# Rework of the near/place preparation: PSUM scratch in place of SBUF mask and square buffers, Q remainders in PSUM, and the accumulator cleared in pieces during the Q projection

A Trainium2 kernel in raw Bass, reviewed for correctness before it was run.

## The reference

~~~python
import numpy as np
import jax
import jax.numpy as jnp
def _softmax(x, axis=-1):
    return jax.nn.softmax(x, axis=axis)
def _gelu(x):
    return jax.nn.gelu(x, approximate=True)
def _silu(x):
    return jax.nn.silu(x)
def _sigmoid(x):
    return jax.nn.sigmoid(x)
def _layernorm(x, axis=-1, eps=1e-05):
    m = jnp.mean(x, axis=axis, keepdims=True)
    v = jnp.var(x, axis=axis, keepdims=True)
    return (x - m) / jnp.sqrt(v + eps)
def _scatter_add(tgt, idx, src, axis=0):
    return tgt.at[idx].add(src)
def _segment_sum(src, seg, n):
    return jax.ops.segment_sum(src, seg, n)
kernel_name = 'mk_gnn_resnorm_d1_gnn_r8_db2771'
def setup_inputs(seed: int=0):
    np.random.seed(seed)
    _w = jnp.asarray
    def _rec_inputs():
        import jax
        import jax.numpy as jnp
        _gk = jax.random.key(seed)
        x = -0.000202 + 1 * jax.random.normal(jax.random.fold_in(_gk, 1), (6250, 128), jnp.float32)
        _s = jax.random.randint(jax.random.fold_in(_gk, 2), (100000,), 0, 6250, jnp.int32)
        _d = jax.random.randint(jax.random.fold_in(_gk, 3), (100000,), 0, 6250, jnp.int32)
        _loop = jnp.arange(6250, dtype=jnp.int32)
        src = jnp.concatenate([_s, _d, _loop])
        dst = jnp.concatenate([_d, _s, _loop])
        _o = jnp.argsort(dst, stable=True)
        src = src[_o]
        dst = dst[_o]
        edge_attr_128 = -6.47781e-05 + 0.999943 * jax.random.normal(jax.random.fold_in(_gk, 11), (206250, 128), jnp.float32)
        return (x, src, dst, edge_attr_128)
    x, src, dst, edge_attr_128 = _rec_inputs()
    def _L0_gnn_setup():
        import jax, jax.numpy as jnp
        import numpy as np
        N_NODES = 6250
        N_EDGES = 200000
        DIM_H = 128
        N_HEADS = 8
        OUT_DIM = DIM_H // N_HEADS
        key = jax.random.key(seed)
        ks = jax.random.split(key, 7)
        scale = 1.0 / np.sqrt(DIM_H)
        return {'h': jax.random.normal(ks[0], (N_NODES, DIM_H), dtype=jnp.float32), 'edge_attr': jax.random.normal(ks[1], (N_EDGES, DIM_H), dtype=jnp.float32), 'WQ': jax.random.normal(ks[2], (DIM_H, DIM_H), dtype=jnp.float32) * scale, 'WK': jax.random.normal(ks[3], (DIM_H, DIM_H), dtype=jnp.float32) * scale, 'WV': jax.random.normal(ks[4], (DIM_H, DIM_H), dtype=jnp.float32) * scale, 'WE': jax.random.normal(ks[5], (DIM_H, DIM_H), dtype=jnp.float32) * scale, 'edge_index': jax.random.randint(ks[6], (2, N_EDGES), 0, N_NODES, dtype=jnp.int64)}
    _L0_gnn_all = _L0_gnn_setup()
    _L0_gnn_in = {k: v for k, v in _L0_gnn_all.items() if k in ('WQ', 'WK', 'WV', 'WE')}
    del _L0_gnn_all
    return {'x': x, 'src': src, 'dst': dst, 'edge_attr_128': edge_attr_128, 'L0_gnn_WQ': _L0_gnn_in['WQ'], 'L0_gnn_WK': _L0_gnn_in['WK'], 'L0_gnn_WV': _L0_gnn_in['WV'], 'L0_gnn_WE': _L0_gnn_in['WE']}
def reference(x, src, dst, edge_attr_128, L0_gnn_WQ, L0_gnn_WK, L0_gnn_WV, L0_gnn_WE):
    import jax
    import jax.numpy as jnp
    def _L0_gnn_ref(h, edge_attr, WQ, WK, WV, WE, edge_index):
        import jax, jax.numpy as jnp
        import numpy as np
        N_NODES = 6250
        N_EDGES = 200000
        DIM_H = 128
        N_HEADS = 8
        OUT_DIM = DIM_H // N_HEADS
        N = h.shape[0]
        H, D = (N_HEADS, OUT_DIM)
        Qh = (h @ WQ).reshape(N, H, D)
        Kh = (h @ WK).reshape(N, H, D)
        Vh = (h @ WV).reshape(N, H, D)
        Eh = (edge_attr @ WE).reshape(-1, H, D)
        src, dst = (edge_index[0], edge_index[1])
        inv_sqrt_d = 1.0 / np.sqrt(D).astype(np.float32)
        score = jnp.einsum('ehd,ehd,ehd->eh', Kh[src], Qh[dst], Eh) * inv_sqrt_d
        score = jnp.exp(jnp.clip(score, -5.0, 5.0))
        msg = Vh[src] * score[:, :, None]
        wV = jax.ops.segment_sum(msg, dst, num_segments=N)
        Z = jax.ops.segment_sum(score, dst, num_segments=N)
        h_out = wV / (Z[:, :, None] + 1e-06)
        return h_out.reshape(N, H * D)
    edge_index = jnp.stack([src, dst])
    x = _layernorm(x + _L0_gnn_ref(x, edge_attr_128, L0_gnn_WQ, L0_gnn_WK, L0_gnn_WV, L0_gnn_WE, edge_index), axis=-1)
    return x
_drawn_inputs = setup_inputs
def setup_inputs(seed=0):
    import zlib
    import numpy as np
    out = dict(_drawn_inputs(seed))
    spreads = {}
    factors = {}
    for name, (base, spread) in spreads.items():
        noise = np.random.default_rng([zlib.crc32(name.encode()), seed]).standard_normal(out[name].shape)
        drawn = base * np.exp(spread * noise) if base else spread * noise
        out[name] = jnp.asarray(drawn.astype(out[name].dtype))
    for name, factor in factors.items():
        out[name] = (out[name] * factor).astype(out[name].dtype)
    return out
~~~

## The kernel before

This version passed the check below.

Parts that the change does not touch are left out, as marked.

~~~python
from contextlib import ExitStack
import concourse.bass as bass
from concourse import mybir
P = 128
F32 = mybir.dt.float32
BF16 = mybir.dt.bfloat16
I32 = mybir.dt.int32
U32 = mybir.dt.uint32
ALU = mybir.AluOpType
ACT = mybir.ActivationFunctionType
AX = mybir.AxisListType
HEADS = 8
TURN = 8
RINGS = 20
EARLY_GROUPS = 8
PROJECT_AT = (0, 1, 3, 4, 6, 7, 9, 10)
NEAR = 42
PARTS = 3
QROWS = 4
FEATS = 4
KV_STAGES = 4
Q_STAGES = 3
HOTS = 4
MSGS = 2
XBUFS = 4
ATTRS = 4
LAG = 5
BIG = 1.0e6
HALF_WINDOW, BASE, STRAYS, FIRST, OPEN = range(5)
COLUMN = (1, 0, 1)
REPEATED_EDGE = 1000.0
SCORE_LIMIT = 5.0
Z_EPS = 1e-6
LN_EPS = 1e-5
ROOT_GUESS = 0x5f3759df
NEWTON_STEPS = 3
def past(g, n):
    return g >= n if isinstance(g, int) else True
def graph_attention_layernorm(nc, x, src, dst, edge_attr, wq, wk, wv, we, out):
    n_nodes, dim = x.shape
    n_edges = src.shape[0]
    TILES = 4
    GROUP = TILES * P
    G = -(-n_edges // GROUP)
    REPEATED = G * GROUP - n_edges
    GC = -(-G // P)
    LAST_ROW = (G - 1) % P
    WIN = -(-n_nodes // P)
    LAST_NODES = n_nodes - (WIN - 1) * P
    DH = dim // HEADS
    MW = dim + HEADS
    SCALE = float(DH) ** -0.5
    assert dim == P and SCALE == 0.25
    CW = 4
    CH = -(-WIN // CW)
    HALF = P // 2
    B_LAST = G // TURN
    EARLY = B_LAST - LAG
    LATE = WIN - EARLY
    RES_WIN = -(-(WIN - 1) // TURN)
    STAGES = 10 + 3 * NEWTON_STEPS
    assert STAGES <= 3 * TURN and 0 < LATE <= TILES
    def chunk_windows(c):
        return min(CW, WIN - c * CW)
    CHX = CH + EARLY_GROUPS
    def products_of(c):
        return 2 * c - (c >= CH)
    def odd_copies(c):
        return c - (c >= CH)
    def edge0(g):
        return min(g * GROUP, n_edges - GROUP) if isinstance(g, int) else g * GROUP
    kv_table = nc.dram_tensor("kv_table", [n_nodes, 2 * dim], F32).ap()
    q_table = nc.dram_tensor("q_table", [n_nodes + 1, PARTS * dim], BF16).ap()
    q_rows = q_table.rearrange("n (k d) -> (n k) d", d=dim)
    near_table = nc.dram_tensor("near_table", [GC * P, 3, GROUP], BF16).ap()
    with ExitStack() as ctx:
        def sb(name, shape, dt=F32):
            return ctx.enter_context(nc.sbuf_tensor(name, shape, dt))
        def pb(name, shape):
            return ctx.enter_context(nc.psum_tensor(name, shape, F32))
        def sem(name):
            return ctx.enter_context(nc.semaphore(name))
# ... lines 83 to 104 left out
        w_q = sb("w_q", [P, dim])
        early_xT = sb("early_xT", [P, 2, GROUP])
        coef = sb("coef", [3, P], BF16)
        third = sb("third", [P, 1], I32)
        near_bias = sb("near_bias", [P, 1])
        int_cols = sb("int_cols", [P, GC, 2], I32)
        base_col = sb("base_col", [P, GC])
        place_cols = sb("place_cols", [P, GC, 3])
        one = sb("one", [P, 1])
        minus_one = sb("minus_one", [P, 1])
        cur = sb("cur", [P, 2, TILES])
        zinv = sb("zinv", [P, LATE, HEADS])
        window_y = sb("window_y", [P, 1, dim])
        stats = sb("stats", [P, LATE, 6])
        mean_var = sb("mean_var", [P, LATE, 2])
        var_eps = sb("var_eps", [P, LATE])
        newton = sb("newton", [P, LATE])
        rstd = sb("rstd", [P, LATE])
        late = sb("late", [1, 1])
        x_in = hot[:, 0:XBUFS, :, :]
        x_last = prod[:, 0:dim]
        q_rest = attrT[:, :, :]
        place_rows = hotT[0:3, :, :].rearrange("r s e -> r (s e)").bitcast(I32)[:, 0:G]
        stray_row = msg[0:1, 1, :, :].rearrange("p t m -> p (t m)")[:, 0:G]
        late_y = prod[:, 0:LATE * dim].rearrange("p (w d) -> p w d", d=dim)
        redo_cell = table[0:1, HALF_WINDOW, 0:1]
        x_res = xT[:, :].rearrange("p (w d) -> p w d", d=dim)
        rows = acc[:, :, :].rearrange("p w m -> p (w m)")
        dst_rows = rows[:, 0:GC * GROUP].bitcast(I32).rearrange("p (c e) -> p c e", c=GC)
        near = rows[:, GC * GROUP:2 * GC * GROUP].rearrange("p (c e) -> p c e", c=GC)
        main = rows[:, 2 * GC * GROUP:3 * GC * GROUP].rearrange("p (c e) -> p c e", c=GC)
        repeated = msg[:, 0, :, :].rearrange("p t m -> p (t m)")[:, 0:GROUP]
        SPARE = 7
        kv_stage = kv[:, RINGS - SPARE - KV_STAGES:RINGS - SPARE, :, :]
        assert EARLY_GROUPS <= RINGS - SPARE - KV_STAGES
        spare = kv[:, RINGS - SPARE:RINGS, :, :].rearrange("p s t d -> p (s t d)")
        square = spare[:, 0:GC * GROUP].rearrange("p (c e) -> p c e", c=GC)
        local_rows = spare[:, GC * GROUP:2 * GC * GROUP].rearrange("p (c e) -> p c e", c=GC)
        place_ints = spare[:, GC * GROUP:2 * GC * GROUP].bitcast(I32).rearrange("p (c e) -> p c e", c=GC)
        feat_rows = spare[:, 2 * GC * GROUP:GC * GROUP * 7 // 2].bitcast(BF16)\
            .rearrange("p (c f e) -> p c f e", c=GC, f=3)
        psT = pb("psT", [P, GROUP])
        psF = pb("psF", [P, GROUP])
        psE = pb("psE", [P, 2, GROUP])
        psQ = pb("psQ", [P, 2, GROUP])
        psW = pb("psW", [P, 2, GROUP])
        psX = [psT, psF]
        turn_bank = [psQ[:, 0, :], psQ[:, 1, :], psW[:, 0, :], psW[:, 1, :]]
        rows_zero = sem("rows_zero")
        x_zero = sem("x_zero")
# ... lines 155 to 157 left out
        first_ok = sem("first_ok")
        acc_zero = sem("acc_zero")
        dst_in = sem("dst_in")
        w_kv_in = sem("w_kv_in")
        w_in = sem("w_in")
        x_at = [sem(f"x_at{i}") for i in range(XBUFS)]
        bias_ok = sem("bias_ok")
        prep = sem("prep")
        near_ok = sem("near_ok")
        repeated_set = sem("repeated_set")
        repeated_ok = sem("repeated_ok")
        squared = sem("squared")
        feat_hi = sem("feat_hi")
        feat_lo = sem("feat_lo")
        near_stored = sem("near_stored")
        turned = sem("turned")
        unturned = sem("unturned")
        places_ok = sem("places_ok")
        places_in = sem("places_in")
        x_tr = sem("x_tr")
# ... lines 178 to 248 left out
        def _(sp):
            def load_x(c):
# ... lines 251 to 256 left out
                else:
                    sp.wait_ge(x_zero, 1)
                    sp.dma_start(x_last[0:LAST_NODES, :], x[(WIN - 1) * P:n_nodes, :]).then_inc(x_at[c % XBUFS], 16)
            def load_indices(b):
                first, n = max(b * TURN, 2), min(TURN, G - 1 - b * TURN) - (2 if b == 0 else 0)
# ... lines 262 to 295 left out
            for c in range(CH):
# ... lines 297 to 312 left out
                elif c == CH - 3:
                    for g in range(ATTRS):
                        load_attr(g)
            sp.wait_ge(feat_lo, 1)
            sp.dma_start(near_table.rearrange("(c p) f e -> p c f e", p=P), feat_rows).then_inc(near_stored, 16)
            for c in range(CH):
                if c == 3:
                    sp.wait_ge(places_ok, 1)
                    for row in range(3):
                        sp.dma_start(table[0:1, row, COLUMN[row]:COLUMN[row] + G], place_rows[row:row + 1, :])\
# ... lines 323 to 339 left out
            for i in range(Q_STAGES):
                sp.wait_ge(q_stored[i], 16 * len(range(i, CH, Q_STAGES)))
            for g in range(QROWS):
                load_near_q(g, bases[g])
            sp.wait_ge(x_pad, 1)
            sp.dma_start(x_res[0:LAST_NODES, WIN - 1, :], x[(WIN - 1) * P:n_nodes, :]).then_inc(x_res_in, 16)
            def load_group(g):
                nonlocal bases
# ... lines 348 to 384 left out
            with sp.If(sp.value_load(table[0:1, STRAYS, G:G + 1], min_val=0, max_val=G) > 0):
                with sp.Fori(0, G) as g:
                    nth = sp.value_load(table[0:1, STRAYS, bass.ds(g, 1)], min_val=0, max_val=G)
                    nth_next = sp.value_load(table[0:1, STRAYS, bass.ds(g + 1, 1)], min_val=0, max_val=G)
                    with sp.If(nth_next > nth):
                        first = sp.value_load(table[0:1, FIRST, bass.ds(g, 1)], min_val=0, max_val=n_edges - GROUP)
                        sp.wait_ge(s_added, nth * WIN + 1)
                        sp.sem_inc(stray_go, 1)
                        sp.dma_start(src_idx[:, 0, :], src[bass.ds(first, GROUP)]
# ... lines 394 to 399 left out
            sp.dma_start(out[EARLY * P:(WIN - 1) * P, :].rearrange("(w p) d -> p w d", p=P),
                         x_res[:, EARLY:WIN - 1, :]).then_inc(stored, 16)
            sp.dma_start(out[(WIN - 1) * P:n_nodes, :], x_res[0:LAST_NODES, WIN - 1, :]).then_inc(stored, 16)
            sp.wait_ge(stored, 16 * (EARLY + 2))
            with sp.If(sp.value_load(redo_cell, min_val=0, max_val=G) > 0):
# ... lines 405 to 411 left out
        def _(pool):
# ... lines 413 to 430 left out
            nc.gpsimd.iota(table[0:1, OPEN, B_LAST * TURN:G + 1], [[0, G + 1 - B_LAST * TURN]], base=2 * EARLY,
                           channel_multiplier=0).then_inc(first_ok, 1)
            nc.gpsimd.memset(repeated, 0.0).then_inc(repeated_set, 1)
            pool.wait_ge(repeated_set, 1)
            nc.gpsimd.affine_select(out=repeated.rearrange("p (t q) -> p t q", t=TILES),
# ... lines 436 to 439 left out
            def gather(g):
# ... lines 441 to 446 left out
                if g == EARLY_GROUPS:
                    for i in range(KV_STAGES):
                        pool.wait_ge(kv_stored[i], 16 * len(range(i, CH, KV_STAGES)))
                if g == G - 1:
                    pool.wait_ge(idx_end, 16)
                if g >= RINGS:
                    pool.wait_ge(msg_ok, g - RINGS + 1)
                if g == RINGS - SPARE:
                    pool.wait_ge(near_stored, 16)
                    pool.wait_ge(unturned, 1)
                for t in range(TILES):
                    if g < EARLY_GROUPS:
# ... lines 459 to 470 left out
            with pool.If(pool.value_load(table[0:1, STRAYS, G:G + 1], min_val=0, max_val=G) > 0):
                with pool.Fori(0, G) as g:
                    nth = pool.value_load(table[0:1, STRAYS, bass.ds(g, 1)], min_val=0, max_val=G)
                    nth_next = pool.value_load(table[0:1, STRAYS, bass.ds(g + 1, 1)], min_val=0, max_val=G)
                    with pool.If(nth_next > nth):
                        pool.wait_ge(s_idx, nth * 32 + 32)
                        pool.sem_inc(go, 1)
                        for t in range(TILES):
                            nc.gpsimd.indirect_dma_start(
                                out=kv[:, 0, t, :], out_offset=None, in_=kv_table,
                                in_offset=bass.IndirectOffsetOnAxis(ap=src_idx[:, 0, t:t + 1], axis=0))\
                                .then_inc(s_kv, 16)
                            nc.gpsimd.indirect_dma_start(
                                out=kv[:, 1, t, 0:PARTS * dim // 2].bitcast(BF16), out_offset=None, in_=q_table,
                                in_offset=bass.IndirectOffsetOnAxis(ap=dst_idx[:, t:t + 1], axis=0))\
                                .then_inc(s_kv, 16)
        @block.tensor
        def _(pe):
            pe.wait_ge(const_ready, 1)
            def turn_local():
                pe.wait_ge(prep, 9)
                for t in range(TILES):
                    for c in range(GC):
                        last = nc.tensor.transpose(turn_bank[t][:, c * P:(c + 1) * P],
                                                   local_rows[:, c, t * P:(t + 1) * P], ident[:, :])
                last.then_inc(turned, 1)
            def turn_columns():
                pe.wait_ge(prep, 12)
                for c in range(GC):
                    last = nc.tensor.matmul(psQ[0:3, 0, c * P:(c + 1) * P], place_cols[:, c, :], ident[:, :],
                                            start=True, stop=True)
                last.then_inc(turned, 1)
            def turn_nodes(c):
                if c < CH:
# ... lines 505 to 516 left out
            def kv_products(c):
# ... lines 518 to 521 left out
                for i in range(0, n, 2):
                    if c >= 1:
                        pe.wait_ge(kv_odd if i else kv_even, odd_copies(c) if i else c)
                    for j in range(i, min(i + 2, n)):
                        nodesT = xT[:, (c * CW + j) * P:(c * CW + j + 1) * P] if c < CH \
# ... lines 527 to 530 left out
            def q_products(c):
                if c >= 2:
                    pe.wait_ge(q_sub, c - 1)
                for i in range(chunk_windows(c)):
                    w = c * CW + i
                    last = nc.tensor.matmul(psW[:, c % 2, i * P:(i + 1) * P], xT[:, w * P:(w + 1) * P], w_q[:, :],
                                            start=True, stop=True)
                last.then_inc(q_mm, 1)
            for c in range(CH):
                turn_nodes(c)
                if c >= 1:
                    kv_products(c - 1)
            kv_products(CH - 1)
            turn_local()
            pe.wait_ge(unturned, 1)
            pe.wait_ge(w_in, 32)
            for c in range(CH):
                q_products(c)
                if c == 1:
                    turn_columns()
                if c in PROJECT_AT:
                    early = CH + PROJECT_AT.index(c)
                    turn_nodes(early)
                    if early > CH:
                        kv_products(early - 1)
            kv_products(CHX - 1)
            pe.wait_ge(places_ok, 1)
            pe.wait_ge(kv_even, CHX)
            pe.wait_ge(kv_odd, CHX - 1)
# ... lines 560 to 642 left out
        def _(act):
# ... lines 644 to 647 left out
            def copy_x(c):
# ... lines 649 to 652 left out
                else:
                    n = GROUP
                    to = early_xT[:, c % 2, :]
                    if c >= CH + 2:
                        act.wait_ge(kv_mm, products_of(c - 1))
                nc.scalar.activation(to, psX[c % 2][:, 0:n], ACT.Copy).then_inc(xT_ok, 1)
            def copy_turned():
                act.wait_ge(turned, 1)
                for t in range(TILES):
                    last = nc.scalar.activation(local[:, t, :], turn_bank[t][:, 0:G], ACT.Copy)
                last.then_inc(unturned, 1)
            def copy_kv(c):
                act.wait_ge(kv_mm, products_of(c) + 2)
                if KV_STAGES <= c < CH:
                    act.wait_ge(kv_stored[c % KV_STAGES], c // KV_STAGES * 16)
                to = kv_stage[:, c % KV_STAGES, 2:4, :] if c < CH else kv[:, c - CH, 2:4, :]
                nc.scalar.activation(to, psE[:, 1, :].rearrange("p (w d) -> p w d", w=2), ACT.Copy).then_inc(kv_odd, 1)
            def near_features(c):
                if c == 0:
                    act.wait_ge(near_ok, 1)
                nc.scalar.activation(feat_rows[:, c, 0, :], near[:, c, :], ACT.Copy, bias=-1.0)
                nc.scalar.activation(square[:, c, :], near[:, c, :], ACT.Square, bias=minus_one[:, 0:1])\
                    .then_inc(squared, 1)
            def square_high(c):
                act.wait_ge(squared, c + 1)
                nc.scalar.activation(feat_rows[:, c, 1, :], square[:, c, :], ACT.Copy).then_inc(feat_hi, 1)
            def q_view(c, part):
                return q_stage[:, c % Q_STAGES, 0:chunk_windows(c), part, :]
            def first_part(c):
                act.wait_ge(q_mm, c + 1)
                if c >= Q_STAGES:
                    act.wait_ge(q_stored[c % Q_STAGES], c // Q_STAGES * 16)
                n = chunk_windows(c)
                nc.scalar.activation(q_view(c, 0), psW[:, c % 2, 0:n * P].rearrange("p (w d) -> p w d", d=dim),
                                     ACT.Copy).then_inc(q_hi, 1)
            def second_part(c):
                act.wait_ge(q_sub, c + 1)
                n = chunk_windows(c)
                nc.scalar.activation(q_view(c, 1), q_rest[:, c % 2, 0:n * P].rearrange("p (w d) -> p w d", d=dim),
                                     ACT.Copy).then_inc(q_mid, 1)
            for c in range(CH):
                copy_x(c)
                if c >= 1:
                    copy_kv(c - 1)
                if 6 <= c < 6 + GC:
                    near_features(c - 6)
                if 7 <= c < 7 + GC:
                    square_high(c - 7)
            copy_turned()
            first_part(0)
            for c in range(CH):
                if c in PROJECT_AT:
                    early = CH + PROJECT_AT.index(c)
                    copy_x(early)
                    if early > CH:
                        copy_kv(early - 1)
                if c + 1 < CH:
# ... lines 710 to 712 left out
            def mark(g):
# ... lines 714 to 720 left out
                slot = hot[:, g % HOTS, :, :]
                nc.scalar.activation(slot, slot, ACT.Relu, scale=-1.0, bias=one[:, 0:1]).then_inc(hot_ok, 1)
            def copy_attr(g):
                act.wait_ge(attr_tr, g + 1)
                if g >= 2:
                    act.wait_ge(e_mm, g - 1)
                nc.scalar.activation(attrT[:, g % 2, :], psT[:, :], ACT.Copy).then_inc(attrT_ok, 1)
            def mark_near(g):
                act.wait_ge(feat_mm, g + 1)
                if g >= 2:
                    act.wait_ge(q_sel, g - 1)
                nc.scalar.activation(hotT[:, g % 2, :], psF[:, :], ACT.Relu, bias=near_bias[:, 0:1]).then_inc(hotT_ok, 1)
            def exponentials(g):
                act.wait_ge(clip, g + 1)
# ... lines 735 to 747 left out
            act.wait_ge(bias_ok, 3)
            act.wait_ge(unturned, 1)
            act.wait_ge(w_in, 32)
            act.wait_ge(q_lo, CH)
# ... lines 752 to 759 left out
            with act.If(act.value_load(table[0:1, STRAYS, G:G + 1], min_val=0, max_val=G) > 0):
                with act.Fori(0, G) as g:
                    nth = act.value_load(table[0:1, STRAYS, bass.ds(g, 1)], min_val=0, max_val=G)
                    nth_next = act.value_load(table[0:1, STRAYS, bass.ds(g + 1, 1)], min_val=0, max_val=G)
                    with act.If(nth_next > nth):
                        act.wait_ge(s_tr, nth + 1)
                        nc.scalar.activation(attrT[:, 0, :], psT[:, :], ACT.Copy).then_inc(s_attrT, 1)
                        act.wait_ge(s_clip, nth + 1)
                        nc.scalar.activation(msg[:, 0, :, dim:MW], clipped[:, :].rearrange("p (t h) -> p t h", h=HEADS),
                                             ACT.Exp, scale=SCALE).then_inc(s_exp, 1)
        @block.vector
        def _(dve):
            nc.vector.memset(dst_rows[:, GC - 1, :], 0).then_inc(rows_zero, 1)
            nc.vector.memset(x_last[LAST_NODES // 32 * 32:P, :], 0.0).then_inc(x_zero, 1)
            nc.vector.memset(one[:, :], 1.0)
            nc.vector.memset(minus_one[:, :], -1.0)
            dve.wait_ge(const_ready, 2)
            nc.vector.tensor_scalar(third[:, :], third[:, :], 7, None, ALU.logical_shift_right).then_inc(bias_ok, 1)
            dve.wait_ge(bias_ok, 1)
            nc.vector.scalar_tensor_tensor(near_bias[:, :], third[:, :], -1.0, third[:, :], ALU.mult, ALU.mult)\
                .then_inc(bias_ok, 1)
            dve.wait_ge(bias_ok, 2)
            nc.vector.tensor_scalar(near_bias[:, :], near_bias[:, :], 1.0, None, ALU.add).then_inc(bias_ok, 1)
            def copy_kv(c):
                n = 1 if c == CH - 1 else 2
                dve.wait_ge(kv_mm, products_of(c) + 1)
                if KV_STAGES <= c < CH:
                    dve.wait_ge(kv_stored[c % KV_STAGES], c // KV_STAGES * 16)
                to = kv_stage[:, c % KV_STAGES, 0:n, :] if c < CH else kv[:, c - CH, 0:2, :]
                nc.vector.tensor_copy(to, psE[:, 0, 0:n * 2 * dim].rearrange("p (w d) -> p w d", w=n))\
                    .then_inc(kv_even, 1)
            def q_view(c, part):
                return q_stage[:, c % Q_STAGES, 0:chunk_windows(c), part, :]
            def rest_view(c):
                return q_rest[:, c % 2, 0:chunk_windows(c) * P].rearrange("p (w d) -> p w d", d=dim)
            def after_first(c):
                dve.wait_ge(q_hi, c + 1)
                if c >= 2:
                    dve.wait_ge(q_lo, c - 1)
                full = psW[:, c % 2, 0:chunk_windows(c) * P].rearrange("p (w d) -> p w d", d=dim)
                nc.vector.tensor_tensor(rest_view(c), full, q_view(c, 0), ALU.subtract).then_inc(q_sub, 1)
            def third_part(c):
                dve.wait_ge(q_mid, c + 1)
                nc.vector.tensor_tensor(q_view(c, 2), rest_view(c), q_view(c, 1), ALU.subtract).then_inc(q_lo, 1)
            def by_tile(edges):
                return edges.rearrange("g (p t) -> g t p", t=TILES)
            def in_tiles(edges):
                return edges.rearrange("g (t p) -> g t p", t=TILES)
            def find_bases():
                dve.wait_ge(dst_in, 48)
                half_windows, bases = int_cols[:, :, HALF_WINDOW], int_cols[:, :, BASE]
                nc.vector.tensor_scalar(bases, dst_rows[:, :, 0], n_nodes - NEAR, None, ALU.min).then_inc(prep, 1)
                dve.wait_ge(prep, 1)
                nc.vector.tensor_scalar(half_windows, bases, 6, None, ALU.logical_shift_right)
                nc.vector.tensor_copy(base_col[:, :], bases).then_inc(prep, 1)
                dve.wait_ge(prep, 2)
                for c in range(GC):
                    last = nc.vector.tensor_scalar(in_tiles(near[:, c, :]), by_tile(dst_rows[:, c, :]),
                                                   base_col[:, c:c + 1], None, ALU.subtract)
                last.then_inc(prep, 1)
            def find_main(half):
                dve.wait_ge(prep, 3 + half)
                if half == 0:
                    nc.vector.tensor_scalar(main, near, 0.0, None, ALU.is_ge).then_inc(prep, 1)
                else:
                    nc.vector.scalar_tensor_tensor(main, near, float(NEAR - 1), main, ALU.is_le, ALU.mult)\
                        .then_inc(prep, 1)
            def keep_main():
                dve.wait_ge(prep, 5)
                nc.vector.scalar_tensor_tensor(near, near, 1.0, main, ALU.add, ALU.mult).then_inc(near_ok, 1)
            def find_places(half):
                if half == 0:
                    for c in range(GC):
                        last = nc.vector.tensor_scalar(in_tiles(place_ints[:, c, :]), by_tile(dst_rows[:, c, :]), P - 1,
                                                       None, ALU.bitwise_and)
                    last.then_inc(prep, 1)
                else:
                    dve.wait_ge(prep, 6)
                    nc.vector.tensor_scalar(local_rows, place_ints, 1.0, None, ALU.add).then_inc(prep, 1)
            def keep_places():
                dve.wait_ge(prep, 7)
                nc.vector.tensor_tensor(local_rows, local_rows, main, ALU.mult).then_inc(prep, 1)
                dve.wait_ge(repeated_ok, 1)
                dve.wait_ge(prep, 8)
                nc.vector.tensor_tensor(local_rows[:, GC - 1, :], local_rows[:, GC - 1, :], repeated, ALU.max)\
                    .then_inc(prep, 1)
            def place_groups():
                half_windows, bases = int_cols[:, :, HALF_WINDOW], int_cols[:, :, BASE]
                nc.vector.tensor_scalar(half_windows, half_windows, 2 * (WIN - 1), None, ALU.min)
                nc.vector.tensor_scalar(bases, bases, float(PARTS), None, ALU.mult)
                nc.vector.tensor_reduce(place_cols[:, :, STRAYS], main, AX.X, ALU.min).then_inc(prep, 1)
                dve.wait_ge(prep, 10)
                nc.vector.tensor_copy(place_cols[:, :, 0:STRAYS], int_cols[:, :, :])
                nc.vector.tensor_scalar(place_cols[:, :, STRAYS], place_cols[:, :, STRAYS], -1.0, 1.0, ALU.mult, ALU.add)\
                    .then_inc(prep, 2)
            def square_low(c):
                dve.wait_ge(feat_hi, c + 1)
                last = nc.vector.tensor_tensor(feat_rows[:, c, 2, :], square[:, c, :], feat_rows[:, c, 1, :],
                                               ALU.subtract)
                if c == GC - 1:
                    last.then_inc(feat_lo, 1)
            for c in range(CH):
                copy_kv(c)
                if c == 1:
                    find_bases()
                elif c == 2:
                    find_main(0)
                elif c == 3:
                    find_main(1)
                elif c == 4:
                    keep_main()
                elif c == 5:
                    find_places(0)
                elif c == 6:
                    find_places(1)
                elif c == 7:
                    keep_places()
                elif c == 8:
                    place_groups()
                if c >= CH - GC:
                    square_low(c - (CH - GC))
            after_first(0)
            for c in range(CH):
                if c + 1 < CH:
                    after_first(c + 1)
                third_part(c)
                if c == 1:
                    dve.wait_ge(turned, 2)
                    nc.vector.tensor_copy(place_rows[:, :], psQ[0:3, 0, 0:G]).then_inc(places_ok, 1)
                if c in PROJECT_AT[1:]:
                    copy_kv(CH + PROJECT_AT.index(c) - 1)
            copy_kv(CHX - 1)
            dve.wait_ge(q_mm, CH)
            nc.vector.memset(x_res[LAST_NODES // 32 * 32:P, WIN - 1, :], 0.0).then_inc(x_pad, 1)
            dve.wait_ge(unturned, 1)
            nc.vector.memset(acc[:, :, :], 0.0).then_inc(acc_zero, 1)
            def count_strays():
                flags = table[0:1, STRAYS, 1:G + 1]
                nc.vector.tensor_copy(stray_row, flags).then_inc(count, 1)
                dve.wait_ge(count, 1)
                nc.vector.tensor_tensor_scan(stray_row, stray_row, stray_row, 0.0, ALU.add, ALU.bypass)\
                    .then_inc(count, 1)
                nc.vector.memset(table[0:1, STRAYS, 0:1], 0)
                dve.wait_ge(count, 2)
                nc.vector.tensor_copy(flags, stray_row).then_inc(count, 1)
# ... lines 905 to 907 left out
                nc.vector.scalar_tensor_tensor(stray_row, table[0:1, OPEN, 1:G + 1], float(2 * EARLY), half_windows,
                                               ALU.min, ALU.is_gt).then_inc(count, 1)
                dve.wait_ge(count, 4)
                nc.vector.tensor_reduce(late[:, :], stray_row, AX.X, ALU.max).then_inc(count, 1)
                dve.wait_ge(count, 5)
                nc.vector.tensor_tensor(redo_cell, late[:, :], table[0:1, STRAYS, G:G + 1], ALU.max)\
                    .then_inc(table_ok, 1)
                dve.wait_ge(table_ok, 1)
            def scores(g, meanwhile):
# ... lines 917 to 924 left out
                nc.vector.tensor_tensor(tiles, kv[:, u, :, 0:dim],
                                        psE[:, g % 2, :].rearrange("p (t d) -> p t d", d=dim), ALU.mult).then_inc(ke, 1)
                meanwhile(0)
                dve.wait_ge(ke, g + 1)
                dve.wait_ge(q_sel, g + 1)
                nc.vector.tensor_tensor(prod[:, :], prod[:, :], psQ[:, g % 2, :], ALU.mult).then_inc(keq, 1)
                meanwhile(1)
                dve.wait_ge(keq, g + 1)
# ... lines 933 to 940 left out
                nc.vector.tensor_scalar(clipped[:, :], score[:, :], SCORE_LIMIT / SCALE, -SCORE_LIMIT / SCALE,
                                        ALU.min, ALU.max).then_inc(clip, 1)
            def messages(g):
                dve.wait_ge(exp_ok, g + 1)
                nc.vector.tensor_tensor(per_head(msg[:, g % MSGS, :, 0:dim]), per_head(kv[:, g % RINGS, :, dim:2 * dim]),
                                        exp_scores(g).unsqueeze(3).to_broadcast([P, TILES, HEADS, DH]),
                                        ALU.mult).then_inc(msg_ok, 1)
            def load_windows(g, n):
                half_windows = load_row(mybir.EngineType.DVE, HALF_WINDOW, g, n, 2 * (WIN - 1))
                return [((h + 1) // 2, h // 2) for h in half_windows]
            def add_sums(g, windows):
# ... lines 952 to 958 left out
                last.then_inc(added, 1)
            def finish(stage, w, n, rows, mark, before):
                windows = bass.ds(w, n)
                v, t, r = var_eps[:, 0:n], newton[:, 0:n], rstd[:, 0:n]
# ... lines 963 to 1001 left out
                last.then_inc(mark, 1)
            def step(g, windows, w=None):
                u = g % TURN
                def meanwhile(i):
                    if i == 0 and g >= 2:
                        add_sums(g - 2, windows)
                    if i == 1 and g >= 1:
                        messages(g - 1)
                    if w is not None and 3 * u + i < STAGES:
                        finish(3 * u + i, w, 1, window_y[:, :, :], finished, w * STAGES)
                scores(g, meanwhile)
            dve.wait_ge(acc_zero, 1)
            dve.wait_ge(places_in, 48)
            windows = load_windows(0, TURN - 2)
            count_strays()
            for u in range(TURN):
                step(u, windows[u - 2] if u >= 2 else None)
            for b in range(1, LAG):
                windows = load_windows(b * TURN - 2, TURN)
                for u in range(TURN):
                    step(b * TURN + u, windows[u])
# ... lines 1023 to 1036 left out
            with dve.If(dve.value_load(table[0:1, STRAYS, G:G + 1], min_val=0, max_val=G) > 0):
                with dve.Fori(0, G) as g:
                    nth = dve.value_load(table[0:1, STRAYS, bass.ds(g, 1)], min_val=0, max_val=G)
                    nth_next = dve.value_load(table[0:1, STRAYS, bass.ds(g + 1, 1)], min_val=0, max_val=G)
                    with dve.If(nth_next > nth):
                        dve.wait_ge(s_added, nth * WIN + 1)
                        where = local[:, :, bass.ds(g, 1)].rearrange("p t a -> p (t a)")
                        nc.vector.tensor_scalar(cur[:, 1, :], where, 0.0, None, ALU.is_equal)
# ... lines 1045 to 1047 left out
                        dve.wait_ge(s_cur, nth * 3 + 1)
                        nc.vector.tensor_tensor(cur[:, 0, :], cur[:, 0, :], cur[:, 1, :], ALU.mult).then_inc(s_cur, 1)
                        dve.wait_ge(s_cur, nth * 3 + 2)
                        nc.vector.tensor_scalar(cur[:, 0, :], cur[:, 0, :], BIG, None, ALU.add).then_inc(s_cur, 1)
                        dve.wait_ge(s_e, nth + 1)
                        dve.wait_ge(s_kv, nth * (2 * TILES * 16) + 2 * TILES * 16)
# ... lines 1054 to 1059 left out
                        dve.wait_ge(s_step, nth * 4 + 1)
                        nc.vector.tensor_tensor(q_sum, q_sum, q_parts[:, :, 2, :], ALU.add).then_inc(s_step, 1)
                        dve.wait_ge(s_step, nth * 4 + 2)
                        nc.vector.tensor_tensor(prod[:, :], prod[:, :], q_sum.rearrange("p t d -> p (t d)"), ALU.mult)\
                            .then_inc(s_step, 1)
                        dve.wait_ge(s_step, nth * 4 + 3)
                        nc.vector.tensor_reduce(score[:, :], prod[:, :].rearrange("p (a d) -> p a d", d=DH), AX.X,
                                                ALU.add).then_inc(s_step, 1)
                        dve.wait_ge(s_step, nth * 4 + 4)
                        nc.vector.tensor_scalar(clipped[:, :], score[:, :], SCORE_LIMIT / SCALE, -SCORE_LIMIT / SCALE,
                                                ALU.min, ALU.max).then_inc(s_clip, 1)
                        dve.wait_ge(s_exp, nth + 1)
                        nc.vector.tensor_tensor(
# ... lines 1073 to 1075 left out
                        with dve.Fori(0, WIN) as w:
# ... lines 1077 to 1084 left out
                            nc.vector.tensor_scalar(cur[:, 0, :], cur[:, 0, :], float(P), None, ALU.subtract)
                            nc.vector.tensor_tensor(at, psW[:, 0, 0:MW], at, ALU.add).then_inc(s_added, 1)
                            dve.wait_ge(s_added, k + 1)
            for stage in range(STAGES):
# ... lines 1089 to 1094 left out
_INS = ["x", "src", "dst", "edge_attr_128", "L0_gnn_WQ", "L0_gnn_WK", "L0_gnn_WV", "L0_gnn_WE"]
_OUT = ((6250, 128), "float32")
def kernel(**inputs):
# ... lines 1098 to 1103 left out
    for name in _INS:
        a = _np.ascontiguousarray(inputs[name])
        arrays[f"in_{name}_dram"] = a
        args.append(nc.dram_tensor(f"in_{name}_dram", a.shape, _mybir.dt.from_np(a.dtype), kind="ExternalInput").ap())
    args.append(nc.dram_tensor("out_0_dram", _OUT[0], _mybir.dt.from_np(_np.dtype(_OUT[1])), kind="ExternalOutput").ap())
# ... lines 1109 to 1112 left out
~~~

## The change

The version shortens the vector engine's setup work. Instead of building a `main` mask, it clamps `near` to [-1, 42], lets the scalar engine write |near - 20.5| into the idle psQ/psW banks, and derives both the kept places and the stray flags from that distance. The squares and the Q-split remainders also move into PSUM, so the spare part of the kv ring drops from seven slots to five. The single large clear of `acc` is split into four memsets placed in the Q loop at the iterations that carry no early projection.

~~~diff
--- before.py
+++ after.py
@@ -13,8 +13,9 @@
 TURN = 8
 RINGS = 20
 EARLY_GROUPS = 8
 PROJECT_AT = (0, 1, 3, 4, 6, 7, 9, 10)
+ZERO_AT = (2, 5, 8, 11)
 NEAR = 42
 PARTS = 3
 QROWS = 4
 FEATS = 4
@@ -62,8 +63,9 @@
     assert STAGES <= 3 * TURN and 0 < LATE <= TILES
     def chunk_windows(c):
         return min(CW, WIN - c * CW)
     CHX = CH + EARLY_GROUPS
+    ZERO_WIN = -(-WIN // len(ZERO_AT))
     def products_of(c):
         return 2 * c - (c >= CH)
     def odd_copies(c):
         return c - (c >= CH)
@@ -110,9 +112,10 @@
         int_cols = sb("int_cols", [P, GC, 2], I32)
         base_col = sb("base_col", [P, GC])
         place_cols = sb("place_cols", [P, GC, 3])
         one = sb("one", [P, 1])
-        minus_one = sb("minus_one", [P, 1])
+        centre = sb("centre", [P, 1])
+        far_col = sb("far_col", [P, GC])
         cur = sb("cur", [P, 2, TILES])
         zinv = sb("zinv", [P, LATE, HEADS])
         window_y = sb("window_y", [P, 1, dim])
         stats = sb("stats", [P, LATE, 6])
@@ -122,27 +125,24 @@
         rstd = sb("rstd", [P, LATE])
         late = sb("late", [1, 1])
         x_in = hot[:, 0:XBUFS, :, :]
         x_last = prod[:, 0:dim]
-        q_rest = attrT[:, :, :]
         place_rows = hotT[0:3, :, :].rearrange("r s e -> r (s e)").bitcast(I32)[:, 0:G]
         stray_row = msg[0:1, 1, :, :].rearrange("p t m -> p (t m)")[:, 0:G]
         late_y = prod[:, 0:LATE * dim].rearrange("p (w d) -> p w d", d=dim)
         redo_cell = table[0:1, HALF_WINDOW, 0:1]
         x_res = xT[:, :].rearrange("p (w d) -> p w d", d=dim)
         rows = acc[:, :, :].rearrange("p w m -> p (w m)")
         dst_rows = rows[:, 0:GC * GROUP].bitcast(I32).rearrange("p (c e) -> p c e", c=GC)
         near = rows[:, GC * GROUP:2 * GC * GROUP].rearrange("p (c e) -> p c e", c=GC)
-        main = rows[:, 2 * GC * GROUP:3 * GC * GROUP].rearrange("p (c e) -> p c e", c=GC)
         repeated = msg[:, 0, :, :].rearrange("p t m -> p (t m)")[:, 0:GROUP]
-        SPARE = 7
+        SPARE = 5
         kv_stage = kv[:, RINGS - SPARE - KV_STAGES:RINGS - SPARE, :, :]
         assert EARLY_GROUPS <= RINGS - SPARE - KV_STAGES
         spare = kv[:, RINGS - SPARE:RINGS, :, :].rearrange("p s t d -> p (s t d)")
-        square = spare[:, 0:GC * GROUP].rearrange("p (c e) -> p c e", c=GC)
-        local_rows = spare[:, GC * GROUP:2 * GC * GROUP].rearrange("p (c e) -> p c e", c=GC)
-        place_ints = spare[:, GC * GROUP:2 * GC * GROUP].bitcast(I32).rearrange("p (c e) -> p c e", c=GC)
-        feat_rows = spare[:, 2 * GC * GROUP:GC * GROUP * 7 // 2].bitcast(BF16)\
+        local_rows = spare[:, 0:GC * GROUP].rearrange("p (c e) -> p c e", c=GC)
+        place_ints = spare[:, 0:GC * GROUP].bitcast(I32).rearrange("p (c e) -> p c e", c=GC)
+        feat_rows = spare[:, GC * GROUP:GC * GROUP * 5 // 2].bitcast(BF16)\
             .rearrange("p (c f e) -> p c f e", c=GC, f=3)
         psT = pb("psT", [P, GROUP])
         psF = pb("psF", [P, GROUP])
         psE = pb("psE", [P, 2, GROUP])
@@ -163,8 +163,9 @@
         x_at = [sem(f"x_at{i}") for i in range(XBUFS)]
         bias_ok = sem("bias_ok")
         prep = sem("prep")
         near_ok = sem("near_ok")
+        away = sem("away")
         repeated_set = sem("repeated_set")
         repeated_ok = sem("repeated_ok")
         squared = sem("squared")
         feat_hi = sem("feat_hi")
@@ -488,8 +489,9 @@
         def _(pe):
             pe.wait_ge(const_ready, 1)
             def turn_local():
                 pe.wait_ge(prep, 9)
+                pe.wait_ge(feat_lo, 1)
                 for t in range(TILES):
                     for c in range(GC):
                         last = nc.tensor.transpose(turn_bank[t][:, c * P:(c + 1) * P],
                                                    local_rows[:, c, t * P:(t + 1) * P], ident[:, :])
@@ -542,13 +544,12 @@
                     kv_products(c - 1)
             kv_products(CH - 1)
             turn_local()
             pe.wait_ge(unturned, 1)
+            turn_columns()
             pe.wait_ge(w_in, 32)
             for c in range(CH):
                 q_products(c)
-                if c == 1:
-                    turn_columns()
                 if c in PROJECT_AT:
                     early = CH + PROJECT_AT.index(c)
                     turn_nodes(early)
                     if early > CH:
@@ -669,14 +670,16 @@
                 nc.scalar.activation(to, psE[:, 1, :].rearrange("p (w d) -> p w d", w=2), ACT.Copy).then_inc(kv_odd, 1)
             def near_features(c):
                 if c == 0:
                     act.wait_ge(near_ok, 1)
-                nc.scalar.activation(feat_rows[:, c, 0, :], near[:, c, :], ACT.Copy, bias=-1.0)
-                nc.scalar.activation(square[:, c, :], near[:, c, :], ACT.Square, bias=minus_one[:, 0:1])\
-                    .then_inc(squared, 1)
+                nc.scalar.activation(turn_bank[c], near[:, c, :], ACT.Abs, bias=centre[:, 0:1]).then_inc(away, 1)
+                nc.scalar.activation(feat_rows[:, c, 0, :], near[:, c, :], ACT.Copy)
+            def square(c):
+                act.wait_ge(prep, 8)
+                nc.scalar.activation(turn_bank[c], near[:, c, :], ACT.Square).then_inc(squared, 1)
             def square_high(c):
                 act.wait_ge(squared, c + 1)
-                nc.scalar.activation(feat_rows[:, c, 1, :], square[:, c, :], ACT.Copy).then_inc(feat_hi, 1)
+                nc.scalar.activation(feat_rows[:, c, 1, :], turn_bank[c], ACT.Copy).then_inc(feat_hi, 1)
             def q_view(c, part):
                 return q_stage[:, c % Q_STAGES, 0:chunk_windows(c), part, :]
             def first_part(c):
                 act.wait_ge(q_mm, c + 1)
@@ -687,18 +690,20 @@
                                      ACT.Copy).then_inc(q_hi, 1)
             def second_part(c):
                 act.wait_ge(q_sub, c + 1)
                 n = chunk_windows(c)
-                nc.scalar.activation(q_view(c, 1), q_rest[:, c % 2, 0:n * P].rearrange("p (w d) -> p w d", d=dim),
+                nc.scalar.activation(q_view(c, 1), psQ[:, c % 2, 0:n * P].rearrange("p (w d) -> p w d", d=dim),
                                      ACT.Copy).then_inc(q_mid, 1)
             for c in range(CH):
                 copy_x(c)
                 if c >= 1:
                     copy_kv(c - 1)
-                if 6 <= c < 6 + GC:
-                    near_features(c - 6)
-                if 7 <= c < 7 + GC:
-                    square_high(c - 7)
+                if 4 <= c < 4 + GC:
+                    near_features(c - 4)
+                elif 8 <= c < 8 + GC:
+                    square(c - 8)
+                if 9 <= c < 9 + GC:
+                    square_high(c - 9)
             copy_turned()
             first_part(0)
             for c in range(CH):
                 if c in PROJECT_AT:
@@ -771,9 +776,9 @@
         def _(dve):
             nc.vector.memset(dst_rows[:, GC - 1, :], 0).then_inc(rows_zero, 1)
             nc.vector.memset(x_last[LAST_NODES // 32 * 32:P, :], 0.0).then_inc(x_zero, 1)
             nc.vector.memset(one[:, :], 1.0)
-            nc.vector.memset(minus_one[:, :], -1.0)
+            nc.vector.memset(centre[:, :], -(NEAR - 1) / 2)
             dve.wait_ge(const_ready, 2)
             nc.vector.tensor_scalar(third[:, :], third[:, :], 7, None, ALU.logical_shift_right).then_inc(bias_ok, 1)
             dve.wait_ge(bias_ok, 1)
             nc.vector.scalar_tensor_tensor(near_bias[:, :], third[:, :], -1.0, third[:, :], ALU.mult, ALU.mult)\
@@ -790,9 +795,9 @@
                     .then_inc(kv_even, 1)
             def q_view(c, part):
                 return q_stage[:, c % Q_STAGES, 0:chunk_windows(c), part, :]
             def rest_view(c):
-                return q_rest[:, c % 2, 0:chunk_windows(c) * P].rearrange("p (w d) -> p w d", d=dim)
+                return psQ[:, c % 2, 0:chunk_windows(c) * P].rearrange("p (w d) -> p w d", d=dim)
             def after_first(c):
                 dve.wait_ge(q_hi, c + 1)
                 if c >= 2:
                     dve.wait_ge(q_lo, c - 1)
@@ -814,86 +819,84 @@
                 nc.vector.tensor_copy(base_col[:, :], bases).then_inc(prep, 1)
                 dve.wait_ge(prep, 2)
                 for c in range(GC):
                     last = nc.vector.tensor_scalar(in_tiles(near[:, c, :]), by_tile(dst_rows[:, c, :]),
-                                                   base_col[:, c:c + 1], None, ALU.subtract)
+                                                   base_col[:, c:c + 1], -1.0, ALU.subtract, ALU.max)
                 last.then_inc(prep, 1)
-            def find_main(half):
-                dve.wait_ge(prep, 3 + half)
-                if half == 0:
-                    nc.vector.tensor_scalar(main, near, 0.0, None, ALU.is_ge).then_inc(prep, 1)
-                else:
-                    nc.vector.scalar_tensor_tensor(main, near, float(NEAR - 1), main, ALU.is_le, ALU.mult)\
-                        .then_inc(prep, 1)
-            def keep_main():
-                dve.wait_ge(prep, 5)
-                nc.vector.scalar_tensor_tensor(near, near, 1.0, main, ALU.add, ALU.mult).then_inc(near_ok, 1)
+            def bound_near():
+                dve.wait_ge(prep, 3)
+                for c in range(GC):
+                    last = nc.vector.tensor_scalar(near[:, c, :], near[:, c, :], float(NEAR), None, ALU.min)
+                last.then_inc(near_ok, 1)
             def find_places(half):
-                if half == 0:
-                    for c in range(GC):
+                if half == 1:
+                    dve.wait_ge(prep, 4)
+                for c in range(GC):
+                    if half == 0:
                         last = nc.vector.tensor_scalar(in_tiles(place_ints[:, c, :]), by_tile(dst_rows[:, c, :]), P - 1,
                                                        None, ALU.bitwise_and)
-                    last.then_inc(prep, 1)
-                else:
-                    dve.wait_ge(prep, 6)
-                    nc.vector.tensor_scalar(local_rows, place_ints, 1.0, None, ALU.add).then_inc(prep, 1)
-            def keep_places():
-                dve.wait_ge(prep, 7)
-                nc.vector.tensor_tensor(local_rows, local_rows, main, ALU.mult).then_inc(prep, 1)
+                    else:
+                        last = nc.vector.tensor_scalar(local_rows[:, c, :], place_ints[:, c, :], 1.0, None, ALU.add)
+                last.then_inc(prep, 1)
+            def keep_places(c):
+                dve.wait_ge(prep, 5)
+                dve.wait_ge(away, c + 1)
+                last = nc.vector.scalar_tensor_tensor(local_rows[:, c, :], turn_bank[c], NEAR / 2, local_rows[:, c, :],
+                                                      ALU.is_le, ALU.mult)
+                if c < GC - 1:
+                    nc.vector.tensor_reduce(far_col[:, c:c + 1], turn_bank[c], AX.X, ALU.max)
+                    return
+                last.then_inc(prep, 1)
+                nc.vector.tensor_reduce(far_col[:, c:c + 1], turn_bank[c], AX.X, ALU.max).then_inc(prep, 2)
                 dve.wait_ge(repeated_ok, 1)
                 dve.wait_ge(prep, 8)
-                nc.vector.tensor_tensor(local_rows[:, GC - 1, :], local_rows[:, GC - 1, :], repeated, ALU.max)\
-                    .then_inc(prep, 1)
+                nc.vector.tensor_tensor(local_rows[:, c, :], local_rows[:, c, :], repeated, ALU.max).then_inc(prep, 1)
             def place_groups():
                 half_windows, bases = int_cols[:, :, HALF_WINDOW], int_cols[:, :, BASE]
                 nc.vector.tensor_scalar(half_windows, half_windows, 2 * (WIN - 1), None, ALU.min)
-                nc.vector.tensor_scalar(bases, bases, float(PARTS), None, ALU.mult)
-                nc.vector.tensor_reduce(place_cols[:, :, STRAYS], main, AX.X, ALU.min).then_inc(prep, 1)
+                nc.vector.tensor_scalar(bases, bases, float(PARTS), None, ALU.mult).then_inc(prep, 1)
                 dve.wait_ge(prep, 10)
                 nc.vector.tensor_copy(place_cols[:, :, 0:STRAYS], int_cols[:, :, :])
-                nc.vector.tensor_scalar(place_cols[:, :, STRAYS], place_cols[:, :, STRAYS], -1.0, 1.0, ALU.mult, ALU.add)\
+                nc.vector.tensor_scalar(place_cols[:, :, STRAYS], far_col[:, :], NEAR / 2, None, ALU.is_gt)\
                     .then_inc(prep, 2)
             def square_low(c):
                 dve.wait_ge(feat_hi, c + 1)
-                last = nc.vector.tensor_tensor(feat_rows[:, c, 2, :], square[:, c, :], feat_rows[:, c, 1, :],
+                last = nc.vector.tensor_tensor(feat_rows[:, c, 2, :], turn_bank[c], feat_rows[:, c, 1, :],
                                                ALU.subtract)
                 if c == GC - 1:
                     last.then_inc(feat_lo, 1)
             for c in range(CH):
                 copy_kv(c)
                 if c == 1:
                     find_bases()
                 elif c == 2:
-                    find_main(0)
+                    bound_near()
                 elif c == 3:
-                    find_main(1)
+                    find_places(0)
                 elif c == 4:
-                    keep_main()
-                elif c == 5:
-                    find_places(0)
-                elif c == 6:
                     find_places(1)
-                elif c == 7:
-                    keep_places()
-                elif c == 8:
+                elif 5 <= c < 5 + GC:
+                    keep_places(c - 5)
+                elif c == 5 + GC:
                     place_groups()
-                if c >= CH - GC:
-                    square_low(c - (CH - GC))
+                if c >= CH - GC + 1:
+                    square_low(c - (CH - GC + 1))
+            square_low(GC - 1)
+            dve.wait_ge(turned, 2)
+            nc.vector.tensor_copy(place_rows[:, :], psQ[0:3, 0, 0:G]).then_inc(places_ok, 1)
             after_first(0)
             for c in range(CH):
                 if c + 1 < CH:
                     after_first(c + 1)
                 third_part(c)
-                if c == 1:
-                    dve.wait_ge(turned, 2)
-                    nc.vector.tensor_copy(place_rows[:, :], psQ[0:3, 0, 0:G]).then_inc(places_ok, 1)
+                if c in ZERO_AT:
+                    i = ZERO_AT.index(c)
+                    nc.vector.memset(acc[:, i * ZERO_WIN:min((i + 1) * ZERO_WIN, WIN), :], 0.0).then_inc(acc_zero, 1)
                 if c in PROJECT_AT[1:]:
                     copy_kv(CH + PROJECT_AT.index(c) - 1)
             copy_kv(CHX - 1)
             dve.wait_ge(q_mm, CH)
             nc.vector.memset(x_res[LAST_NODES // 32 * 32:P, WIN - 1, :], 0.0).then_inc(x_pad, 1)
-            dve.wait_ge(unturned, 1)
-            nc.vector.memset(acc[:, :, :], 0.0).then_inc(acc_zero, 1)
             def count_strays():
                 flags = table[0:1, STRAYS, 1:G + 1]
                 nc.vector.tensor_copy(stray_row, flags).then_inc(count, 1)
                 dve.wait_ge(count, 1)
@@ -1009,9 +1012,9 @@
                         messages(g - 1)
                     if w is not None and 3 * u + i < STAGES:
                         finish(3 * u + i, w, 1, window_y[:, :, :], finished, w * STAGES)
                 scores(g, meanwhile)
-            dve.wait_ge(acc_zero, 1)
+            dve.wait_ge(acc_zero, len(ZERO_AT))
             dve.wait_ge(places_in, 48)
             windows = load_windows(0, TURN - 2)
             count_strays()
             for u in range(TURN):
~~~

## The check

The check is the build for the chip, then a run in the instruction-level simulator with its race detector on. The run must end, and the outputs must be finite and agree with the reference within bounds. The ways it can end:

A. it passes
B. a data race: two accesses to the same memory (SBUF, PSUM or DRAM) that nothing orders, a PSUM bank conflict among them
C. a semaphore race: a wait that different increments can meet, or an increment or clear that is not ordered with a wait and can change what the wait sees
D. deadlock or hang: instructions wait on each other for ever, whether the build finds the cycle, the simulator stops, or the run times out
E. NaN or inf turns up in an output or on the way
F. wrong values: finite, but they differ from the reference by more than the check allows
G. a read of memory that was never written or still holds another tile's data, or an access out of bounds
H. the build refuses the kernel: no space, an operand or instruction that the hardware rules do not allow, or a check of the builder such as low-precision accumulation
I. the chip stops the program with an error

## The review, before the run

Sizes: G=403, GC=4, WIN=49, CH=13, CHX=21, ZERO_WIN=13.

**`prep` counts.** `find_bases` brings it to 3, `find_places` to 4 and 5. The last `keep_places` takes it to 6, then 8 through `then_inc(prep, 2)`, then 9. `place_groups` makes 10, then 12. The PE waits on 9 and 12, the ACT wait on 8 and the DVE waits on 5, 8 and 10 all match. There is one in-order producer, so no other increment can satisfy a wait.

**turn_bank reuse (psQ/psW).**
- ACT writes the Abs result and increments `away`; DVE reads bank c after `away >= c+1`.
- ACT overwrites with Square only after `act.wait_ge(prep, 8)`, which the last `tensor_reduce` posts, so every DVE read is over.
- `square_high` waits on `squared`, and `square_low` waits on `feat_hi`.
- PE transposes into these banks only after the new `pe.wait_ge(feat_lo, 1)`.
- `turn_columns` follows `unturned`. In the first loop PE otherwise uses only psT, psF and psE, so no bank collides.

**Q remainders in psQ.** `after_first(c)` writes bank c%2 after `q_lo >= c-1`. ACT reads it after `q_sub`, and `third_part` after `q_mid`. Each DVE instruction has only one PSUM input, and PSUM writes are fp32. PE's later psQ use follows `pe.wait_ge(kv_even, CHX)`. Increment 21 comes from `copy_kv(CHX - 1)`, which DVE issues after `third_part(12)`.

**Least trusted place.** DVE copies `place_rows` from `psQ[0:3, 0, 0:G]`, and `after_first(0)` then writes `psQ[:, 0]`. DVE does not wait on `places_ok`, and `q_hi` does not depend on that copy. Only DVE program order separates this read from the later write. `after_first` does wait on `q_lo` for the same kind of reuse, so the pattern is inconsistent. The documented same-engine hazard is read-after-write, however. Here an earlier read is followed by a later write on an in-order engine, with waits on PE and ACT work in between. It should hold unless the detector demands a semaphore even here.

**acc clears.** `acc` aliases `dst_rows` and `near`. The last readers of `near` are ACT's `square` calls, ordered through `feat_hi` 4 and then `turned` 2 before the first memset. `dst_rows` is last read in `find_places(0)`, whose completion DVE waited for. The pieces 0:13, 13:26, 26:39 and 39:49 cover all windows. The wait is `len(ZERO_AT)` = 4.

**Ring.** The spare is 5×1024 = 5120 floats: `local_rows` takes 0:2048 and `feat_rows` 2048:5120, an exact fit. `kv_stage` moves to slots 11..14, which gathers from g=8 on protect by `kv_stored`. Slots 15..19 are guarded at g=15 by `near_stored` and `unturned`.

**Deadlock.** ACT stalls at c=8 on `prep` 8, which needs DVE's `copy_kv(8)`, hence PE's `kv_products(8)`. That needs `copy_x(8)` and odd copies up to chunk 7, which ACT issues before the stall. The last `square_low` needs `feat_hi` 4 from ACT at c=12, which is independent of `turn_local`. The chain `feat_lo`, `turned` 1, `unturned`, `turned` 2 then runs straight through without `w_in` or Q work.

**Numerics.**
- Kept values 0..41 lie at distance at most 20.5 and clamped strays at 21.5, so the threshold 21 separates them exactly.
- The unshifted `near` equals the old shifted value minus 1 for kept edges.
- A high stray at 42 has a place of zero, so its finite clipped message is dropped. Groups average about 16 destination nodes, so strays should be absent.
- Squares up to 1764 split exactly into two bf16 parts.

**Uninitialised data.** `centre` is memset before `near_ok`. `far_col` is fully written by four reduces before `prep` 8.

**Build.** `minus_one`, `main` and `q_rest` have no remaining use in the shown code. SBUF growth is a few bytes, and one semaphore is added.

Chances: A 0.68, B 0.15, C 0.01, D 0.04, E 0.01, F 0.04, G 0.02, H 0.04, I 0.01.

Forecast: A

## The result

The version failed with a data race.

~~~text
RaceCondition: Single-core race (core 0)
WRITE(psQ) without proper synchronization with prior op READ(psQ) which is DVE instruction #57, but this WRITE is only synchronized with DVE instructions through #56.
Prior Instruction I-32339 : DVE TensorCopy wait:S[turned]>=2 out=[dt.int32@hotT_set:[[512, 3], [1, 403]]] in=[dt.float32@psQ_set:[[1024, 3], [1, 403]]]  update:S[places_ok]++1
Current Instruction I-32341 : DVE TensorTensor wait:S[q_hi]>=1 out=[dt.float32@psQ_set:[[1024, 128], [1, 512]]] in=[dt.float32@psW_set:[[1024, 128], [1, 512]], dt.bfloat16@q_stage_set:[[4608, 128], [384, 4], [1, 128]]] op=AluOpType.subtract  update:S[q_sub]++1
~~~

## The repair

A later version passed the same check. Against the failing version:

~~~diff
--- before.py
+++ after.py
@@ -877,18 +877,19 @@
                 elif 5 <= c < 5 + GC:
                     keep_places(c - 5)
                 elif c == 5 + GC:
                     place_groups()
                 if c >= CH - GC + 1:
                     square_low(c - (CH - GC + 1))
             square_low(GC - 1)
             dve.wait_ge(turned, 2)
             nc.vector.tensor_copy(place_rows[:, :], psQ[0:3, 0, 0:G]).then_inc(places_ok, 1)
+            dve.wait_ge(places_ok, 1)
             after_first(0)
             for c in range(CH):
                 if c + 1 < CH:
                     after_first(c + 1)
                 third_part(c)
                 if c in ZERO_AT:
                     i = ZERO_AT.index(c)
                     nc.vector.memset(acc[:, i * ZERO_WIN:min((i + 1) * ZERO_WIN, WIN), :], 0.0).then_inc(acc_zero, 1)
                 if c in PROJECT_AT[1:]:
~~~

## Why

**Fault.** The race is on PSUM bank `psQ[:, 0]`, between two consecutive vector-engine instructions. The lines are:

- `nc.vector.tensor_copy(place_rows[:, :], psQ[0:3, 0, 0:G]).then_inc(places_ok, 1)`, which reads partitions 0 to 2, columns 0 to 402.
- `nc.vector.tensor_tensor(rest_view(c), full, q_view(c, 0), ALU.subtract).then_inc(q_sub, 1)` in `after_first(0)`, where `rest_view` is now `psQ[:, c % 2, ...]`. It writes all 128 partitions, columns 0 to 511.

These are the tool's prior and current instructions, with the same patterns: `[[1024, 3], [1, 403]]` read and `[[1024, 128], [1, 512]]` written. The write covers every byte of the read.

**Where it came from.** Before the change, `q_rest = attrT[:, :, :]` held the remainders in SBUF. No vector instruction in the Q loop wrote `psQ`, so the place copy at `c == 1` needed no order against `after_first`. The change moves the remainders into `psQ` and moves the copy ahead of `after_first(0)`. That puts read and write in the right code order, but no wait makes the write follow the read's completion.

**What the existing waits prove.**

- `after_first(0)` waits only on `q_hi`, because `if c >= 2` skips the `q_lo` wait.
- `q_hi` reaches 1 through ACT's `first_part(0)`, which waits on `q_mm`.
- `q_mm` comes from PE's `q_products(0)`. In code order that follows `turn_local` (`pe.wait_ge(feat_lo, 1)`) and `turn_columns` (`pe.wait_ge(prep, 12)`).
- `feat_lo` is posted by `square_low(GC - 1)`, the last vector compute instruction before the copy.

In the shown code, that chain vouches for vector work up to `square_low(GC - 1)` and stops one instruction short of the copy. This fits the message: the copy is "DVE instruction #57" and the write is "only synchronized with DVE instructions through #56". The message does not name #56, so its identity is read from the code.

The copy's own completion signal is `places_ok`. In the shown code PE waits on it after the whole Q loop, and the SP wait feeds the table load. Neither leads to the first `q_hi`.

**Repair.** The added `dve.wait_ge(places_ok, 1)` stands between the copy and `after_first(0)`. The copy posts that increment on completion, so the write is ordered after the read has finished. This is a real ordering edge, not a way of hiding the access. It cannot deadlock, because the copy that posts the semaphore precedes the wait in the same queue.

The repair diff shown contains only this line, and the later version passed. So the remaining parts of the change needed no correction for this check: the Abs and Square scratch in PSUM, the smaller `SPARE`, the four clears and the new `feat_lo` wait.

**Not settled.** The evidence does not show whether the simulator's values were wrong in the failing run, because the detector stopped it. Nor does it show what the extra wait costs in time.

## On a chip

The evidence does not settle this. If the subtract's writes overtook the copy's reads, `place_rows` would receive Q remainders in place of window numbers, base numbers or stray flags. The Trainium skill page "VectorE: DVE Perf Modes" measures stale data between two instructions for a same-engine read-after-write with no semaphore and reports no such measurement for a write after a read. The `q_hi` wait, which needs PE and ACT work first, probably makes the window small but does not prove it closed.

## The review in hindsight

The review found the exact place, named it least trusted and described the pair correctly, then forecast A with B at 0.15. The step that went wrong is: "The documented same-engine hazard is read-after-write, however. Here an earlier read is followed by a later write on an in-order engine, with waits on PE and ACT work in between. It should hold unless the detector demands a semaphore even here."

Two things were assumed there. The first is that program order on one engine counts as order for the check. The code spoke against this: `dve.wait_ge(q_lo, c - 1)` in `after_first` guards the same buffer against the same kind of pair, a vector read in `third_part` followed by a vector write. The review saw that line and called the pattern "inconsistent", but did not take it as evidence.

The second is that the waits in between help. The review had itself noted that "`q_hi` does not depend on that copy". Tracing `q_hi` back through `q_mm` to `feat_lo` shows that it vouches for the vector instruction just before the copy and no further.

The other suspicions it closed agree with the one-line repair that passed.

## What to carry to other kernels

When a scratch buffer moves into memory that the same engine has just read, look for a wait between that read and the first write, even if both sit in one in-order queue. The race detector here rejected a vector write after a vector read that was ordered by program order alone. For each intervening wait, trace the semaphore back to the last instruction whose completion it proves; a chain through two other engines can stop one instruction short. A `c >= 2` style guard on a reused buffer leaves the first trips unguarded, so check what used that memory before the loop.
